# A change to a kernel

A Trainium2 kernel in raw Bass. Each change is traced through the code before it is run; then its result is given, and at the end why.

## The inputs

The reference program's inputs, by name, type and shape:

~~~text
L0_attn_hidden_states: float32 [2, 1024, 256]
L0_attn_Wq: float32 [256, 256]
L0_attn_Wk: float32 [256, 256]
L0_attn_Wv: float32 [256, 256]
L0_attn_Wo: float32 [256, 256]
L0_attn_splat_positions: float32 [16, 8, 16]
L0_attn_splat_directions: float32 [16, 8, 16]
L0_attn_splat_log_scales: float32 [16, 8]
L0_attn_splat_log_amplitudes: float32 [16, 8]
L0_attn_directional_strength: float32 []
L0_attn_position_sensitivity: float32 []
L0_attn_gsa_strength: float32 []
L0_ffn_gate_w: float32 [256, 768]
L0_ffn_up_w: float32 [256, 768]
L0_ffn_down_w: float32 [768, 256]
L0_ffn_gate_scale: float32 [768]
L0_ffn_up_scale: float32 [768]
L0_ffn_down_scale: float32 [256]
L1_attn_memory: float32 [256, 128]
L1_attn_Wq: float32 [1024, 256]
L1_attn_Wk: float32 [1024, 128]
L1_attn_Wv: float32 [1024, 128]
L1_attn_Wo: float32 [256, 1024]
L1_attn_log_beta: float32 [8]
L1_attn_g_state: float32 [256]
L1_attn_b_state: float32 [256]
L1_attn_g_mem: float32 [128]
L1_attn_b_mem: float32 [128]
L1_ffn_ln1_w: float32 [256]
L1_ffn_ln2_w: float32 [256]
L1_ffn_kv_d_w: float32 [256, 64]
L1_ffn_q_d_w: float32 [256, 64]
L1_ffn_k_u_w: float32 [64, 128]
L1_ffn_v_u_w: float32 [64, 256]
L1_ffn_q_u_w: float32 [64, 128]
L1_ffn_rope_k_w: float32 [256, 128]
L1_ffn_rope_q_w: float32 [64, 128]
L1_ffn_o_w: float32 [256, 256]
L1_ffn_sh_gate: float32 [256, 128]
L1_ffn_sh_up: float32 [256, 128]
L1_ffn_sh_down: float32 [128, 256]
L1_ffn_r_gate: float32 [7, 256, 128]
L1_ffn_r_up: float32 [7, 256, 128]
L1_ffn_r_down: float32 [7, 128, 256]
L1_ffn_router_w: float32 [256, 7]
L1_ffn_router_b: float32 [7]
~~~

## The kernel

This version passes the check below. Parts that the changes do not touch are left out, as marked.

~~~python
from collections import deque
from contextlib import ExitStack, contextmanager
from itertools import islice
import numpy as np
import concourse.bass as bass
from concourse import mybir
F32 = mybir.dt.float32
F32R = mybir.dt.float32r
BF16 = mybir.dt.bfloat16
U32 = mybir.dt.uint32
ALU = mybir.AluOpType
ACT = mybir.ActivationFunctionType
X_AXIS = mybir.AxisListType.X
P = 128
B, S, D = 2, 1024, 256
T = B * S
NT = T // P
DC = D // P
NB = T // 512
H, HD, NS = 16, 16, 8
# ... lines 21 to 28 left out
REC = 64
HALF = P // 2
STACK = HALF - 1
def f32(x):
    return x.bitcast(F32)
class Kernel:
    def __init__(self, nc, ctx, ins, out):
        self.nc, self.ctx, self.ins, self.out = nc, ctx, ins, out
# ... lines 37 to 52 left out
    def sems(self, names):
        return [self.sem(n) for n in names.split()]
    def sb(self, name, shape, dt=F32):
# ... lines 56 to 60 left out
    def ps(self, name, shape, dt=F32):
        self.n += 1
        n = int(np.prod(shape[1:]))
        t = self.scopes[-1].enter_context(self.nc.psum_tensor(f"{name}_{self.n}", [P, -(-n // 512) * 512], dt))
        dims = "abcd"[:len(shape) - 1]
        return t[:, 0:n].rearrange(f"p ({' '.join(dims)}) -> p {' '.join(dims)}",
                                   **dict(zip(dims, shape[1:]))) if len(dims) > 1 else t[:, 0:n]
# ... lines 68 to 92 left out
def products(e, out, pairs):
    last = None
    for n, (lhsT, rhs) in enumerate(pairs):
        last = e.matmul(out, lhsT, rhs, start=n == 0, stop=n == len(pairs) - 1)
    return last
def three(wh, wl, xh, xl, chunks=DC):
# ... lines 99 to 119 left out
        for half in (0, HALF):
# ... lines 121 to 127 left out
        for half in (0, HALF):
# ... lines 129 to 133 left out
        self.mean, self.var, self.half = k.sb("mean", [P, n]), k.sb("var", [P, n]), k.sb("half", [P, n])
# ... lines 135 to 138 left out
        st, mean, var, half = self.st, self.mean, self.var, self.half
# ... lines 140 to 153 left out
class FirstNorm(Stage):
    def __init__(self, k, rest, rounding):
        self.k, self.rest, self.rounding = k, rest, rounding
        self.vals, self.xh, self.xl = k.vals, k.xh, k.xl
# ... lines 158 to 162 left out
            self.pv = [k.ps("pv", [P, D]) for _ in range(2)]
# ... lines 164 to 180 left out
    def pe(self, e):
        k = self.k
        e.wait_ge(self.wvl_made, 1)
        for t in range(NT + 1):
            p = t % 2
            if t < NT:
# ... lines 187 to 189 left out
                for c in range(DC):
                    turn = e.transpose(self.pt[p][:, c, :], self.xn[p][:, c * P:(c + 1) * P], k.ident[:])
                turn.then_inc(self.turned, 1)
            if t:
                ts = slice((t - 1) * P, t * P)
# ... lines 195 to 216 left out
    def dve(self, e):
# ... lines 218 to 226 left out
        for t in range(NT + 1):
# ... lines 228 to 232 left out
            if t:
                ts = slice((t - 1) * P, t * P)
# ... lines 235 to 242 left out
class QueriesAndKeys(Stage):
# ... lines 244 to 248 left out
        self.w, self.wh, self.wl = (k.sb(n, [P, DC, 2 * D], t) for n, t in (("w", F32), ("wh", F32R), ("wl", F32R)))
        self.pos, self.dirs, self.half = (k.sb(n, [P, DC, P]) for n in ("pos", "dirs", "half"))
        self.ph, self.dh = k.sb("ph", [P, HD]), k.sb("dh", [P, HD])
# ... lines 252 to 258 left out
            self.hi, self.lo = ([[k.sb(n, [P, 512], F32R) for _ in range(DC)] for _ in range(2)] for n in ("hi", "lo"))
# ... lines 260 to 265 left out
        self.sent = [k.sem("sent") for _ in range(2 * DC)]
# ... lines 267 to 270 left out
    def sp(self, e):
        k = self.k
        for n in range(self.ROUNDS):
            i, s = n // 2, n % 2
            scratch, cols = (k.rec_q, k.rec_k)[s], slice((i % 2) * 512, (i % 2) * 512 + 512)
            for c in range(DC):
                e.wait_ge(self.lo_made, 2 * n + c + 1)
                for r, t in ((0, self.hi), (HD, self.lo)):
                    h0 = (i // 2) * H + c * 8
                    e.dma_start(scratch[h0:h0 + 8, r:r + HD, cols], f32(t[s][c][:])).then_inc(self.sent[2 * s + c], 16)
            e.wait_ge(self.f_steps, 6 * (n + 1))
            for r in range(4):
                h0 = (i // 2) * H
# ... lines 284 to 363 left out
    def dve(self, e):
# ... lines 365 to 369 left out
        def split(n):
            i, s, scale = n // 2, n % 2, (HD ** -0.5, 1.0)[n % 2]
# ... lines 372 to 399 left out
        for n in range(self.ROUNDS):
# ... lines 401 to 405 left out
            f1, f2, g, th, fs = self.f1[s], self.f2[s], self.g[s], self.th[s], self.fs[s]
# ... lines 407 to 425 left out
class SwiGLUWeights:
# ... lines 427 to 432 left out
    def scratch(self, k):
# ... lines 434 to 468 left out
class SwiGLU(Stage):
# ... lines 470 to 479 left out
            self.py = [k.ps("py", [P, D]) for _ in range(2)]
# ... lines 481 to 490 left out
    def pe(self, e):
        w = self.w
        e.wait_ge(w.scales_loaded, 48)
        for i in range(NB + 1):
            x = slice(i * 512, i * 512 + 512)
            for f in range(FC):
# ... lines 497 to 509 left out
                if i and 1 <= f <= 4:
# ... lines 511 to 514 left out
                    ts = slice((f - 1) * P, f * P)
# ... lines 516 to 571 left out
    def scale(self, e, n):
# ... lines 573 to 588 left out
        for part in self.parts:
            part.pe(e)
    def act(self, e):
        for part in self.parts:
            part.act(e)
    def dve(self, e):
        for part in self.parts:
            part.dve(e)
    def pool(self, e):
        for part in self.parts:
            part.pool(e)
    def sp(self, e):
        for part in self.parts:
# ... lines 602 to 605 left out
class AttentionOperands:
    def __init__(self, k, kinds, scope, early):
        self.early = early
        self.kinds, self.nk = kinds, len(kinds)
        self.heads = 4 // self.nk
# ... lines 611 to 618 left out
    def others(self, k):
        for _ in range(self.early, 3):
            self.qs.append(k.sb("queries", [P, 2, S], F32R))
            self.ks.append(k.sb("keys", [P, 2, S], F32R))
# ... lines 623 to 628 left out
    PARTS = 16
    def load(self, k, e, g):
        p = g % 3
        for w, (_, tile, at, first) in enumerate(self.of):
            u, q, keys = self.head(g, w), self.qs[p][:, tile, :], self.ks[p][:, tile, :]
            for t, r, src, n in ((q, 0, k.rec_q, 32), (q, 32, k.rec_q, 16), (keys, 0, k.rec_k, 16), (keys, 16, k.rec_k, 32)):
                e.dma_start(f32(t[at + r:at + r + n, :]), src[u, first:first + n, :]).then_inc(self.loaded[p], 16)
class AttentionStart(Stage):
# ... lines 637 to 639 left out
    def clear(self, e):
        t = self.t
        self.records.wait_stored(e)
        for p in range(t.early):
            e.memset(f32(t.qs[p][:]), 0.0).then_inc(self.made, 1)
            e.memset(f32(t.ks[p][:]), 1.0).then_inc(self.made, 1)
# ... lines 646 to 684 left out
class FirstMaxima:
    def __init__(self, k):
        self.k, self.ops = k, None
        self.units = [(w, chunk) for chunk in Attention.CHUNKS for w in (0, 2)]
        self.negmax, self.rows = k.sb("negmax", [P, 2, 4, QT]), k.sb("rows", [4 * QT, P], F32R)
        self.x_in, self.x_read, self.steps, self.whole, self.sent = k.sems("x_in x_read steps whole sent")
# ... lines 691 to 697 left out
    def turn(self, e):
        e.wait_ge(self.whole, 1)
        e.matmul(self.px[0:4 * QT, 0, 0:P], self.negmax[:, 0].rearrange("p w t -> p (w t)"), self.k.ident[:],
                 start=True, stop=True).then_inc(self.x_in, 1)
# ... lines 702 to 704 left out
    def row(self, e):
# ... lines 706 to 722 left out
        self.rows = [k.sb("rows", [4 * QT, P], F32R) for _ in range(2)]
# ... lines 724 to 730 left out
class Attention(Stage):
# ... lines 732 to 735 left out
        self.k, self.ops, self.t, self.records = k, operands, t, records
        self.begun, self.before = begun, 0 if begun is None else 1
        self.order = self.ORDERS[operands.nk]
        self.vals, self.heads = k.vals, k.heads
# ... lines 740 to 747 left out
    def score_steps(self):
# ... lines 749 to 753 left out
        pairs = [(head, i) for i in range(len(self.blocks)) for head in range(2)]
# ... lines 755 to 765 left out
    def schedule(self):
# ... lines 767 to 770 left out
        values = deque()
# ... lines 772 to 819 left out
        half, j = self.blocks[i]
        return block_width(half, j), j >= 4 * half
    def sp(self, e):
        k, tl, t = self.k, self.ops, self.t
# ... lines 824 to 843 left out
    def pe(self, e):
        k, tl, ops = self.k, self.t, self.ops
# ... lines 846 to 906 left out
    def act(self, e):
        tl, n = self.t, len(self.blocks)
# ... lines 909 to 923 left out
    def dve(self, e):
        tl = self.t
        places, turns, rec, most_steps = 0, 0, Steps(self.rec_steps), Steps(self.max_steps)
        for what, g, w, arg in self.units:
# ... lines 928 to 948 left out
            elif what == "turn":
# ... lines 950 to 953 left out
                part = tl.rec[turns % 2]
# ... lines 955 to 967 left out
    def pool(self, e):
        tl, n = self.t, len(self.blocks)
# ... lines 970 to 990 left out
class OutputAndMemory(Stage):
    def __init__(self, k):
        self.k = k
        self.heads = k.heads
# ... lines 995 to 1006 left out
            self.pa = [[k.ps("pa", [P, 2, D]) for _ in range(3)]]
            with k.scope():
                self.py = [k.ps("py", [P, 2, D]) for _ in range(3)]
            self.pa.append([k.ps("pa", [P, 2, D]) for _ in range(3)])
# ... lines 1011 to 1023 left out
    def pe(self, e):
        k = self.k
        def turn(t):
            e.wait_ge(self.o_made, t + 1)
            if t >= 3:
                e.wait_ge(self.added, t - 2)
            for c in range(DC):
                x = e.transpose(self.py[t % 3][:, 0, c * P:(c + 1) * P], self.o[t % 4][:, c * P:(c + 1) * P], k.ident[:])
            x.then_inc(self.turned, 1)
        def keys(h):
# ... lines 1034 to 1037 left out
            e.matmul(self.pv[:], self.wv[:, h, :], self.mt[:], start=True, stop=True).then_inc(self.k_in, 1)
# ... lines 1039 to 1068 left out
    def act(self, e):
        k = self.k
        for t in range(NT):
# ... lines 1072 to 1076 left out
            e.wait_ge(self.turned, t + 1)
            if t >= 4:
                e.wait_ge(self.y_in, t - 3)
            e.activation(self.ot[t % 4][:], self.py[t % 3][:, 0].rearrange("p (c q) -> p c q", c=DC),
                         ACT.Copy).then_inc(self.ot_made, 1)
        e.wait_ge(self.beta_halved, 1)
        def keys(h):
# ... lines 1084 to 1086 left out
            e.activation(self.kt[h % 2][:], self.pk[:], ACT.Copy, scale=self.beta[:, h:h + 1]).then_inc(self.kt_made, 1)
# ... lines 1088 to 1091 left out
        for h in range(HH):
            e.wait_ge(self.folded, h + 1)
            e.activation(k.to_scores[:, h], self.pa[h % 2][0][:], ACT.Copy).then_inc(self.a_out, 1)
            e.activation(k.again[:, h], self.pa[h % 2][1][:], ACT.Copy).then_inc(self.a_out, 1)
# ... lines 1096 to 1100 left out
    def dve(self, e):
        k = self.k
        mem, of_x, of_h = Steps(self.mem_steps), Steps(self.x_steps), Steps(self.h_steps)
        for t in range(NT):
# ... lines 1105 to 1108 left out
            if t == 14:
# ... lines 1110 to 1114 left out
                for m in range(MC):
                    e.tensor_scalar(self.mn[:, m, :], self.mem[:, m, :], self.mm.mean[:, m:m + 1], self.mm.var[:, m:m + 1],
                                    ALU.subtract, ALU.mult).then_inc(self.mem_normed, 1)
# ... lines 1118 to 1123 left out
        e.tensor_scalar(self.mt[:], self.pa[0][0][:, 0], self.gm[:], self.bm[:], ALU.mult, ALU.add).then_inc(self.mt_made, 1)
        e.wait_ge(self.added, NT)
        self.mx.start(e, k.x, of_x, [NT - 1])
        def keys(h):
# ... lines 1128 to 1130 left out
            e.tensor_copy(self.vt[h % 2][:], self.pv[:]).then_inc(self.vt_made, 1)
# ... lines 1132 to 1137 left out
        for h in range(HH):
            for t in (2 * h, 2 * h + 1):
                e.tensor_scalar(k.h[:, t, :], k.x[:, t, :], self.mx.mean[:, t:t + 1], self.mx.var[:, t:t + 1],
                                ALU.subtract, ALU.mult).then_inc(self.h_made, 1)
            e.wait_ge(self.folded, h + 1)
            e.tensor_copy(k.to_out[:, h], self.pa[h % 2][2][:]).then_inc(self.c_out, 1)
# ... lines 1144 to 1157 left out
    def pool(self, e):
        for t in range(NT):
            if t >= 4:
                e.wait_ge(self.turned, t - 3)
            e.tensor_copy(self.o[t % 4][:].rearrange("p (h d) -> p h d", h=H),
                          self.heads[:, t // QT * H:(t // QT + 1) * H, t % QT, :]).then_inc(self.o_made, 1)
class Hopfield(Stage):
# ... lines 1165 to 1174 left out
    def __init__(self, k):
# ... lines 1176 to 1196 left out
        (self.loaded, self.consts, self.tau_made, self.xn_made, self.state_in, self.xt_made, self.scored, self.s_made, self.top_made,
         self.ra_made, self.rp_made, self.ra_read, self.rp_read, self.cut_made, self.turned, self.wt_made,
         self.y_in, self.y_out, self.math) = k.sems(
            "loaded consts tau_made xn_made state_in xt_made scored s_made top_made ra_made rp_made ra_read rp_read cut_made "
            "turned wt_made y_in y_out math")
        (self.least_made, self.first_made, self.joint_made, self.first_asked, self.joint_asked, self.first_root,
         self.joint_root, self.move_made, self.next_move_made) = k.sems(
            "least_made first_made joint_made first_asked joint_asked first_root joint_root move_made next_move_made")
        self.summed, self.spread_made, self.pool_steps = k.sems("summed spread_made pool_steps")
    def tile(self, g, i):
        return 2 * (g % 4 + 4 * (g // 12)) + i
# ... lines 1208 to 1238 left out
    def sp(self, e):
        e.dma_start(self.gs[:], self.k.ins["g_state"]).then_inc(self.loaded, 16)
        e.dma_start(self.bs[:], self.k.ins["b_state"]).then_inc(self.loaded, 16)
        e.wait_ge(self.loaded, 32)
    def pe(self, e):
        e.drain()
        k = self.k
        def turn(g, q):
            n = 8 * g + q
            e.wait_ge(self.cut_made, n + 1)
            if n >= 2:
                e.wait_ge(self.wt_made, n - 1)
            if q < 2 and self.begins(g + 4):
                e.wait_ge(self.xt_made, self.tile(g + 4, q) + 1)
            for h in range(2):
                for c in range(2):
                    x = e.transpose(self.pt[n % 2][:, 2 * h + c, :], self.view(g, q)[:, h, c * P:(c + 1) * P], k.ident[:])
            x.then_inc(self.turned, 1)
# ... lines 1257 to 1310 left out
    def act(self, e):
# ... lines 1312 to 1324 left out
        def joint_root(beat):
            n, part = beat - 1, self.joint(beat)
            e.wait_ge(self.joint_asked, n)
            e.activation(self.root[1][:, part], self.y[:, part], ACT.Sqrt).then_inc(self.joint_root, 1)
        def square(g, q):
            n = 8 * g + q
            e.wait_ge(self.turned, n + 1)
            e.activation(self.view(g, q).rearrange("p h n -> p (h n)"), self.pt[n % 2][:].rearrange("p a t -> p (a t)"),
                         ACT.Square).then_inc(self.wt_made, 1)
        def scores(g, i, half):
# ... lines 1335 to 1338 left out
            e.activation(self.sw[g % 5][:, i, 4 * half:4 * half + 4, :], self.pss[n % 2][:], ACT.Copy).then_inc(self.s_made, 1)
# ... lines 1340 to 1372 left out
    def pool(self, e):
# ... lines 1374 to 1382 left out
        def state(g):
            for i in range(2):
# ... lines 1385 to 1387 left out
                e.tensor_scalar(self.xn[n % 2][:], k.h[:, n, :], k.hop_mean[:, n:n + 1], k.hop_scale[:, n:n + 1],
                                ALU.subtract, ALU.mult).then_inc(self.xn_made, 1)
# ... lines 1390 to 1407 left out
        def spread(g):
            e.wait_ge(self.summed, g + 1)
# ... lines 1410 to 1427 left out
    def start(self, e, g):
        e.wait_ge(self.top_made, 16 * (g + 1))
        e.tensor_tensor_scan(self.sums[:].rearrange("p h n -> p (h n)"), self.carry[:],
                             self.top[g % 4][:].rearrange("p h n -> p (h n)"), 0.0, ALU.mult,
                             ALU.add).then_inc(self.summed, 1)
# ... lines 1433 to 1462 left out
    def joint_step(self, e, beat, step, read_a, read_p):
        n, part, now, then = beat - 1, self.joint(beat), beat % 2, 1 - beat % 2
        rounds, later = slice(1 + part.start, 1 + part.stop), slice(2 + part.start, 2 + part.stop)
        def values(par, which):
            return self.st[par][:, which].rearrange("p r q (h s) -> p r (q h) s", h=2)
# ... lines 1468 to 1521 left out
    def dve(self, e):
# ... lines 1523 to 1568 left out
        for beat in self.beats():
# ... lines 1570 to 1589 left out
                largest(w, 0, 1, joint)
            if 0 in rounds:
                moments(rounds[0], 0, joint)
            finish(joint)
            for tile in self.ADDS_LATE.get(beat, ()):
                result(*tile)
            late = self.first_step(e, rounds[0], step, self.bn_a, self.bn_p) if 0 in rounds else iter(())
            if w is not None:
                largest(w, 1, 0, late)
                largest(w, 1, 1, late)
# ... lines 1600 to 1613 stand in the diff
            self.lo = {n: k.sb(n + "l", shape, F32R) for n, _, shape in self.names}
            self.cos, self.sin, self.ln1 = k.sb("cos", [P, S]), k.sb("sin", [P, S]), k.sb("ln1", [P, DC])
            self.xn = [k.sb("xn", [P, D]) for _ in range(8)]
            self.xh, self.xl = ([k.sb(n, [P, DC, 512], F32R) for _ in range(2)] for n in ("xh", "xl"))
            self.dh, self.dl = ([k.sb(n, [P, 512], F32R) for _ in range(2)] for n in ("dh", "dl"))
            self.ta, self.tb = ([k.sb(n, [P, 512]) for _ in range(2)] for n in ("ta", "tb"))
            self.pt = [k.ps("pt", [P, DC, P]) for _ in range(2)]
            self.pd = k.ps("pd", [P, 512])
            self.pa, self.pb = [k.ps("pa", [P, 512]) for _ in range(2)], [k.ps("pb", [P, 512]) for _ in range(2)]
# ... lines 1623 to 1632 stand in the diff
    def sp(self, e):
        k, ops = self.k, self.operands
        e.dma_start(self.ln1[:], k.ins["ln1_w"]).then_inc(self.ln_loaded, 16)
# ... lines 1636 to 1649 stand in the diff
                e.wait_ge(self.cleared, 2)
                ops.load(k, e, 0)
        for g in range(1, ops.early):
            e.wait_ge(self.cleared, 2 * (g + 1))
            ops.load(k, e, g)
    def wait_stored(self, e):
        for n in range(4):
# ... lines 1657 to 1664 stand in the diff
            if t >= 2:
                e.wait_ge(self.xl_made, DC * (t - 1))
            for c in range(DC):
                x = e.transpose(self.pt[t % 2][:, c, :], self.xn[t % 8][:, c * P:(c + 1) * P], k.ident[:])
            x.then_inc(self.turned, 1)
# ... lines 1670 to 1699 stand in the diff
        latents(0)
        for i in range(NB):
            more = i + 1 < NB
            if more:
                turn(4 * i + 4)
                turn(4 * i + 5)
# ... lines 1706 to 1724 stand in the diff
        def high(t):
# ... lines 1726 to 1732 stand in the diff
        def norm(t):
            if t >= 8:
                e.wait_ge(self.turned, t - 7)
            e.activation(self.xn[t % 8][:], k.h[:, t, :], ACT.Copy, scale=k.rms[:, t:t + 1]).then_inc(self.xn_by_act, 1)
        def values(i, t):
            u = 4 * i + t
            e.wait_ge(self.v_in, u + 1)
            e.activation(self.vals[:, u:u + 1, :, 0:HD], self.pv[:].rearrange("p (o h d) -> p o h d", o=1, h=H),
                         ACT.Copy).then_inc(self.v_out, 1)
# ... lines 1742 to 1756 stand in the diff
            high(t)
        e.wait_ge(self.wd_loaded, 16)
        e.activation(self.hi["wd"][:], self.raw["wd"][:], ACT.Copy).then_inc(self.hi_made, 1)
        latents(0)
        e.wait_ge(self.w_loaded, 16 * (len(self.names) - 1))
        for n, _, _ in self.names[1:]:
            e.activation(self.hi[n][:], self.raw[n][:], ACT.Copy).then_inc(self.hi_made, 1)
        e.wait_ge(self.vals_clear, 2)
# ... lines 1765 to 1790 stand in the diff
            i, ts = t // 4, slice(t % 4 * P, (t % 4 + 1) * P)
            e.wait_ge(self.xh_made, DC * (t + 1))
            for c in range(DC):
                e.scalar_tensor_tensor(self.xl[i % 2][:, c, ts], self.pt[t % 2][:, c, :], self.ln1[:, c:c + 1],
                                       f32(self.xh[i % 2][:, c, ts]), ALU.mult, ALU.subtract).then_inc(self.xl_made, 1)
# ... lines 1796 to 1815 stand in the diff
        for t in range(4):
            low(t)
        for m, (n, _, _) in enumerate(self.names):
            e.wait_ge(self.hi_made, m + 1)
            e.tensor_tensor(self.lo[n][:], self.raw[n][:], f32(self.hi[n][:]), ALU.subtract).then_inc(self.lo_made, 1)
            if m == 0:
                latents(0)
        e.wait_ge(self.rope_loaded, 32)
        for i in range(NB):
            more = i + 1 < NB
            if more:
# ... lines 1827 to 1846 stand in the diff
        e.memset(self.vals[:], 0.0).then_inc(self.vals_clear, 1)
        e.wait_ge(self.vals_clear, 1)
        e.memset(self.vals[:, :, :, HD:HD + 1], 1.0).then_inc(self.vals_clear, 1)
        def clear(g, keys):
            tile = (ops.qs, ops.ks)[keys][g]
# ... lines 1852 to 1863 stand in the diff
        self.k = k
        self.xh, self.xl = k.xh, k.xl
        self.heads = k.heads
        with k.scope():
            self.wo = k.sb("wo", [P, DC, D])
            self.g, self.u = k.sb("g", [P, DC, NE * P]), k.sb("u", [P, DC, NE * P])
            self.gh, self.gl, self.uh, self.ul = (k.sb(n, [P, DC, NE * P], F32R) for n in ("gh", "gl", "uh", "ul"))
            self.dw = k.sb("dw", [P, NE, D])
            self.dh, self.dl = (k.sb(n, [P, NE, D], F32R) for n in ("dh", "dl"))
# ... lines 1873 to 1875 left out
            self.xs = [k.sb("xs", [P, DC, P]) for _ in range(4)]
# ... lines 1877 to 1883 left out
            with k.scope():
                self.o = [k.sb("o", [P, D]) for _ in range(NT)]
                self.ot = [k.sb("ot", [P, DC, P]) for _ in range(4)]
                self.po = [k.ps("po", [P, 2, D]) for _ in range(4)]
                self.pt = [k.ps("pt", [P, DC, P]) for _ in range(2)]
                self.pl = [k.ps("pl", [P, 64]) for _ in range(2)]
            self.zh, self.zl = ([k.sb(n, [P, 512], F32R) for _ in range(3)] for n in ("zh", "zl"))
            self.pg, self.pu = [k.ps("pg", [P, 512]) for _ in range(2)], [k.ps("pu", [P, 512]) for _ in range(2)]
            self.py = [k.ps("py", [P, D]) for _ in range(4)]
        (self.wo_loaded, self.small_loaded, self.loaded, self.dw_loaded, self.o_made, self.o_turned, self.ot_made,
         self.o_in, self.added, self.stats, self.var_made, self.squares, self.root_made, self.rms_made, self.xn_made,
         self.turned, self.xh_made, self.xl_made, self.xs_made, self.logits_in, self.logits_out, self.hi_made,
         self.lo_made, self.steps, self.sig_made, self.gate_in, self.up_in, self.silu_made, self.fused, self.h_added,
         self.y_in, self.y_read, self.dh_made, self.dl_made, self.zh_made, self.zl_made, self.shared) = k.sems(
            "wo_loaded small_loaded loaded dw_loaded o_made o_turned ot_made o_in added stats var_made squares root_made "
            "rms_made xn_made turned xh_made xl_made xs_made logits_in logits_out hi_made lo_made steps sig_made gate_in "
            "up_in silu_made fused h_added y_in y_read dh_made dl_made zh_made zl_made shared")
    def sp(self, e):
        k = self.k
        e.dma_start(self.wo[:], k.ins["lat_o"]).then_inc(self.wo_loaded, 16)
        for tile, name in ((self.ln2, "ln2_w"), (self.rb, "router_b"), (self.rw, "router_w")):
            e.dma_start(tile[:], k.ins[name]).then_inc(self.small_loaded, 16)
        for tile, name in ((self.g, "moe_gate"), (self.u, "moe_up")):
            e.dma_start(tile[:], k.ins[name]).then_inc(self.loaded, 16)
        e.dma_start(self.dw[:], k.ins["moe_down"]).then_inc(self.dw_loaded, 16)
    def steps_before(self):
        return range(NT + self.LOGITS)
    def pe(self, e):
        k = self.k
        def turn(t):
            e.wait_ge(self.o_made, t + 1)
            if t >= 4:
                e.wait_ge(self.added, t - 3)
            for c in range(DC):
                x = e.transpose(self.po[t % 4][:, 0, c * P:(c + 1) * P], self.o[t][:, c * P:(c + 1) * P], k.ident[:])
            x.then_inc(self.o_turned, 1)
# ... lines 1920 to 1922 left out
        for u in self.steps_before():
# ... lines 1924 to 1931 left out
            if 0 <= t < NT:
# ... lines 1933 to 1937 left out
                x.then_inc(self.turned, 1)
# ... lines 1939 to 1950 left out
        def down(m):
# ... lines 1952 to 1954 left out
            if m < NE:
                e.wait_ge(self.dl_made, n + 1)
            for t in range(4):
                ts = slice(t * P, (t + 1) * P)
                if m:
                    e.wait_ge(self.y_read, 4 * (m - 1) + t + 1)
                products(e, self.py[t][:], [(zh[:, ts], self.dh[:, n, :]), (zh[:, ts], self.dl[:, n, :]),
                                            (zl[:, ts], self.dh[:, n, :])]).then_inc(self.y_in, 1)
# ... lines 1963 to 1979 left out
    def act(self, e):
        k = self.k
        for u in self.steps_before():
            t = u
            if t < NT:
# ... lines 1985 to 1987 left out
                e.activation(self.ot[t % 4][:], self.po[t % 4][:, 0].rearrange("p (c q) -> p c q", c=DC),
                             ACT.Copy).then_inc(self.ot_made, 1)
# ... lines 1990 to 1993 left out
            if 0 <= b < NT // 4 and u % 4 == 3:
                e.wait_ge(self.rms_made, b + 1)
                for t in range(4 * b, 4 * b + 4):
                    if t >= 8:
                        e.wait_ge(self.turned, t - 7)
                    e.activation(self.xn[t % 8][:], k.h[:, t, :], ACT.Copy, scale=k.rms[:, t:t + 1]).then_inc(self.xn_made, 1)
            t = u - self.TURN
            if 0 <= t < NT:
                if t == 0:
                    e.wait_ge(self.small_loaded, 48)
                e.wait_ge(self.turned, t + 1)
                for c in range(DC):
                    e.activation(self.xh[:, c, t * P:(t + 1) * P], self.pt[t % 2][:, c, :], ACT.Copy,
                                 scale=self.ln2[:, c:c + 1]).then_inc(self.xh_made, 1)
            if u == 5 or u == 8:
                e.wait_ge(self.loaded, 32)
                hi, raw = (self.gh, self.g) if u == 5 else (self.uh, self.u)
                e.activation(hi[:], raw[:], ACT.Copy).then_inc(self.hi_made, 1)
        e.wait_ge(self.dw_loaded, 16)
        e.activation(self.dh[:], self.dw[:], ACT.Copy).then_inc(self.dh_made, 1)
        logits = self.probs[:, :, 0:NR]
        e.wait_ge(self.logits_out, NT)
        e.activation(logits, logits, ACT.Exp, scale=-1.0).then_inc(self.sig_made, 1)
        for m in range(NB * NE):
# ... lines 2018 to 2025 left out
            e.activation(self.zh[m % 3][:], self.hz[m % 3][:], ACT.Copy).then_inc(self.zh_made, 1)
# ... lines 2027 to 2059 left out
    def dve(self, e):
# ... lines 2061 to 2066 left out
        for u in self.steps_before():
# ... lines 2068 to 2086 left out
            if 0 <= t < NT:
                e.wait_ge(self.xh_made, DC * (t + 1))
                for c in range(DC):
                    e.scalar_tensor_tensor(self.xl[:, c, t * P:(t + 1) * P], self.pt[t % 2][:, c, :], self.ln2[:, c:c + 1],
                                           f32(self.xh[:, c, t * P:(t + 1) * P]), ALU.mult,
                                           ALU.subtract).then_inc(self.xl_made, 1)
# ... lines 2093 to 2099 left out
        def down(m):
# ... lines 2101 to 2131 left out
    def pool(self, e):
        k = self.k
        for t in range(NT):
            e.tensor_copy(self.o[t][:].rearrange("p (h d) -> p h d", h=H),
                          self.heads[:, t // QT * H:(t // QT + 1) * H, t % QT, :]).then_inc(self.o_made, 1)
        for m, (lo, raw, hi) in enumerate(((self.gl, self.g, self.gh), (self.ul, self.u, self.uh))):
            e.wait_ge(self.hi_made, m + 1)
            for n in range(NE):
                w = slice(n * P, (n + 1) * P)
                e.tensor_tensor(lo[:, :, w], raw[:, :, w], f32(hi[:, :, w]), ALU.subtract).then_inc(self.lo_made, 1)
        for t in range(NT):
# ... lines 2143 to 2146 left out
            e.tensor_tensor(self.xs[t % 4][:], f32(self.xh[:, :, x]), f32(self.xl[:, :, x]), ALU.add).then_inc(self.xs_made, 1)
        def low(m):
            e.wait_ge(self.zh_made, m + 1)
            if m >= 3:
                e.wait_ge(self.y_in, 4 * (m - 2))
            e.tensor_tensor(self.zl[m % 3][:], self.hz[m % 3][:], f32(self.zh[m % 3][:]), ALU.subtract).then_inc(self.zl_made, 1)
        def add(t):
            e.tensor_tensor(k.x[:, t, :], k.x[:, t, :], k.h[:, t, :], ALU.add).then_inc(self.h_added, 1)
        def low_down(n):
            e.tensor_tensor(self.dl[:, n, :], self.dw[:, n, :], f32(self.dh[:, n, :]), ALU.subtract).then_inc(self.dl_made, 1)
        e.wait_ge(self.dh_made, 1)
# ... lines 2158 to 2180 left out
def stages(k):
    first = k.used()
    k.rec_q = k.nc.dram_tensor("rec_q", [B * H, REC, S], F32, kind="Internal").ap()
    k.rec_k = k.nc.dram_tensor("rec_k", [B * H, REC, S], F32, kind="Internal").ap()
    k.x = k.sb("x", [P, NT, D])
    k.vals = k.sb("vals", [P, NT, H, 32])
    place = k.vals[:].rearrange("p t h d -> p (t h d)")
    k.h, half = place[:, 0:NT * D].rearrange("p (t d) -> p t d", t=NT), place[:, NT * D:]
    k.hop_mean, k.hop_scale, k.rms = k.sb("hop_mean", [P, NT]), k.sb("hop_scale", [P, NT]), k.sb("rms", [P, NT])
    out = [Constants(k)]
    with ExitStack() as kept:
        with k.scope():
            k.blend = k.sb("blend", [P, 4, 4])
            opening = FirstMaxima(k)
            with ExitStack() as held:
                with k.scope():
                    k.xh, k.xl = k.sb("xh", [P, DC, T], F32R), k.sb("xl", [P, DC, T], F32R)
                    weights = SwiGLUWeights(k)
                    with k.scope():
                        weights.scratch(k)
                        rest = QueriesAndKeys(k, weights)
# ... lines 2202 to 2206 left out
                k.heads = k.sb("heads", [P, B * H, QT, HD])
# ... lines 2208 to 2216 left out
    k.heads = half.rearrange("p (u t d) -> p u t d", u=B * H, t=QT)
    with k.scope() as layer:
        k.vals = k.sb("vals", [P, NT, H, 32])
# ... lines 2220 to 2266 left out
def layout(a):
    f = {n: np.asarray(v, np.float32) if np.ndim(v) == 0 else np.asarray(v) for n, v in a.items()}
    def rows(w):
        return w.reshape(-1, P, w.shape[1]).transpose(1, 0, 2)
    def spread(v, n=P):
        return np.broadcast_to(np.asarray(v).reshape(1, -1), (n, np.asarray(v).size))
    def col(v):
        return v.reshape(-1, P).T
    o = {}
    x = rows(f["L0_attn_hidden_states"].reshape(T, D))
    o["x_a"], o["x_b"] = x[:, :NT // 2], x[:, NT // 2:]
    o["wqk0"] = rows(np.concatenate([f["L0_attn_Wq"].T, f["L0_attn_Wk"].T], 1))
    o["wv0"], o["wo0"] = rows(f["L0_attn_Wv"].T), rows(f["L0_attn_Wo"].T)
    pos, dirs = f["L0_attn_splat_positions"], f["L0_attn_splat_directions"]
    for name, t in (("splat_pos", pos), ("splat_dir", dirs), ("neg_half", None)):
        m = np.zeros((D, H * NS), np.float32)
        for h in range(H):
            m[h * HD:(h + 1) * HD, h * NS:(h + 1) * NS] = -0.5 if t is None else t[h].T
        o[name] = rows(m)
    o["pos_rows"], o["dir_rows"] = pos.reshape(P, HD), dirs.reshape(P, HD)
    o["splat_scalars"] = np.concatenate(
        [f["L0_attn_splat_log_scales"].reshape(P, 1), f["L0_attn_splat_log_amplitudes"].reshape(P, 1)]
        + [spread(f["L0_attn_" + n]) for n in ("directional_strength", "position_sensitivity", "gsa_strength")], 1)
    o["gate_w"], o["up_w"], o["down_w"] = (rows(f[f"L0_ffn_{n}_w"]).reshape(P, -1) for n in ("gate", "up", "down"))
    o["gate_s"], o["up_s"] = col(f["L0_ffn_gate_scale"]), col(f["L0_ffn_up_scale"])
    o["down_s"] = spread(f["L0_ffn_down_scale"])
    o["memory"] = rows(f["L1_attn_memory"])
    o["hop_q"] = rows(f["L1_attn_Wq"])
    for n, w in (("hop_k", "Wk"), ("hop_v", "Wv")):
        o[n] = f["L1_attn_" + w].T.reshape(P, HH, P)
    o["hop_o"] = rows(f["L1_attn_Wo"].T)
    o["g_mem"], o["b_mem"] = col(f["L1_attn_g_mem"]), col(f["L1_attn_b_mem"])
    o["g_state"], o["b_state"] = col(f["L1_attn_g_state"]), col(f["L1_attn_b_state"])
    o["log_beta"] = spread(f["L1_attn_log_beta"])
    g = {n[7:]: v for n, v in f.items() if n.startswith("L1_ffn_")}
# ... lines 2302 to 2329 stand in the diff
    o["moe_down"] = np.concatenate([g["sh_down"][None], g["r_down"]]).transpose(1, 0, 2)
    o["router_w"] = rows(np.concatenate([g["router_w"], np.zeros((D, 64 - NR), np.float32)], 1))
    o["router_b"] = spread(g["router_b"])
    return {n: np.ascontiguousarray(v) for n, v in o.items()}
def kernel(**inputs):
    import concourse.bacc as bacc
    from concourse.bass_utils import run_bass_kernel_spmd
    nc = bacc.Bacc("TRN2", target_bir_lowering=False, num_devices=1)
    arrays = layout(inputs)
    ins = {n: nc.dram_tensor("in_" + n, a.shape, mybir.dt.from_np(a.dtype), kind="ExternalInput").ap()
           for n, a in arrays.items()}
    out = nc.dram_tensor("out", (P, NT, D), F32, kind="ExternalOutput").ap()
    two_layer_kernel(nc, ins, out)
    r = run_bass_kernel_spmd(nc, [{"in_" + n: a for n, a in arrays.items()}], core_ids=[0])
    return np.ascontiguousarray(r.results[0]["out"].transpose(1, 0, 2).reshape(B, S, D))
~~~

## The check

Each version is built for the chip and then run in the instruction-level simulator with its race detector on. The run must end, and the outputs must be finite and agree with the reference within bounds. A version can fail by a data race, a semaphore race, a deadlock, NaN or inf, wrong values, a read of memory that it has not written, or a refusal by the build. The simulator fills memory that was never written with NaN and refuses most reads of bytes that still belong to an earlier tile.

## Change 1, to the kernel above

~~~diff
--- before.py
+++ after.py
@@ -1600,14 +1600,14 @@
                 self.start(e, w)
         result(self.n - 1, 1)
 class LatentProjections(Stage):
-    PARTS = ((0, 0), (1, 0), (0, 1), (1, 1))
+    PLAIN_Q, PLAIN_K, TURNED_Q, TURNED_K = range(4)
+    PARTS = ((0, 0), (1, 0), (0, HD // 2), (1, HD // 2))
+    SCALES = (HD ** -0.5, 1.0, HD ** -0.5, 1.0)
     stores_go_on = True
     def __init__(self, k, operands, place):
         self.k, self.operands = k, operands
         self.vals = k.vals
-        self.names = (("wd", "lat_down", [P, DC, P]), ("qa", "lat_qa", [P, D]), ("qb", "lat_qb", [P, D]),
-                      ("kd", "lat_kd", [P, D]), ("ka", "lat_ka", [P, DC, D]), ("kb", "lat_kb", [P, DC, D]),
-                      ("vu", "lat_v", [P, D]))
+        self.names = (("wd", "lat_down", [P, DC, P]), ("lat", "lat_up", [P, 3 * P]), ("xk", "lat_rope_k", [P, DC, 2 * P]))
         with k.scope():
             self.raw = {n: k.sb(n, shape) for n, _, shape in self.names}
             self.hi = {n: k.sb(n + "h", shape, F32R) for n, _, shape in self.names}
@@ -1620,13 +1620,13 @@
             self.pt = [k.ps("pt", [P, DC, P]) for _ in range(2)]
             self.pd = k.ps("pd", [P, 512])
             self.pa, self.pb = [k.ps("pa", [P, 512]) for _ in range(2)], [k.ps("pb", [P, 512]) for _ in range(2)]
-            self.pv = k.ps("pv", [P, D])
+            self.pv = k.ps("pv", [P, 2, D])
         (self.ln_loaded, self.wd_loaded, self.w_loaded, self.rope_loaded, self.hi_made, self.lo_made, self.xn_by_dve,
          self.xn_by_act, self.turned, self.xh_made, self.xl_made, self.vals_clear, self.cleared, self.down, self.dh_made,
-         self.dl_made, self.a_in, self.b_in, self.ta_made, self.tb_made, self.summed, self.th_made, self.tl_made,
-         self.v_in, self.v_out) = k.sems(
+         self.dl_made, self.plain_in, self.a_in, self.b_in, self.ta_made, self.tb_made, self.summed, self.th_made,
+         self.tl_made, self.v_in, self.v_out) = k.sems(
             "ln_loaded wd_loaded w_loaded rope_loaded hi_made lo_made xn_by_dve xn_by_act turned xh_made xl_made vals_clear "
-            "cleared down dh_made dl_made a_in b_in ta_made tb_made summed th_made tl_made v_in v_out")
+            "cleared down dh_made dl_made plain_in a_in b_in ta_made tb_made summed th_made tl_made v_in v_out")
         self.sent = [k.sem("sent") for _ in self.PARTS]
         parts = [place[:, 512 * n:512 * n + 512].bitcast(F32R) for n in range(8)]
         self.th, self.tl = parts[:4], parts[4:]
@@ -1636,14 +1636,14 @@
         for n, src, _ in self.names:
             e.dma_start(self.raw[n][:], k.ins[src]).then_inc(self.wd_loaded if n == "wd" else self.w_loaded, 16)
         for tile, src in ((self.cos, "rope_cos"), (self.sin, "rope_sin")):
-            e.dma_start(tile[:], k.ins[src][:, 0:S]).then_inc(self.rope_loaded, 16)
+            e.dma_start(tile[:], k.ins[src]).then_inc(self.rope_loaded, 16)
         for i in range(NB):
-            for n, (s, c) in enumerate(self.PARTS):
-                scratch, h0 = (k.rec_q, k.rec_k)[s], (i // 2) * H + c * 8
+            h0, cols = (i // 2) * H, slice((i % 2) * 512, (i % 2) * 512 + 512)
+            for n, (s, row) in enumerate(self.PARTS):
+                scratch = (k.rec_q, k.rec_k)[s]
                 e.wait_ge(self.tl_made, 4 * i + n + 1)
-                for r, t in ((0, self.th), (HD, self.tl)):
-                    e.dma_start(scratch[h0:h0 + 8, r:r + HD, (i % 2) * 512:(i % 2) * 512 + 512],
-                                f32(t[n])).then_inc(self.sent[n], 16)
+                for r, t in ((row, self.th), (HD + row, self.tl)):
+                    e.dma_start(scratch[h0:h0 + H, r:r + HD // 2, cols], f32(t[n])).then_inc(self.sent[n], 16)
             if i == 1:
                 for n in range(4):
                     e.wait_ge(self.sent[n], 64)
@@ -1657,8 +1657,9 @@
             e.wait_ge(self.sent[n], 32 * NB)
     def pe(self, e):
         k, hi, lo = self.k, self.hi, self.lo
+        low, high = slice(0, HALF), slice(HALF, P)
         def turn(t):
-            if t % 8 < 4 and t < 4:
+            if t < 4:
                 e.wait_ge(self.xn_by_dve, t + 1)
             else:
                 e.wait_ge(self.xn_by_act, t - 3)
@@ -1670,30 +1671,53 @@
         def xs(i, w, c0):
             return three(lambda a: hi[w][:, a, c0:c0 + P], lambda a: lo[w][:, a, c0:c0 + P],
                          lambda a: self.xh[i % 2][:, a, :], lambda a: self.xl[i % 2][:, a, :])
-        def lat(i, w, c0):
+        def ups(i, half, c0):
             dh, dl = self.dh[i % 2], self.dl[i % 2]
-            return [(hi[w][:, c0:c0 + P], dh[:]), (lo[w][:, c0:c0 + P], dh[:]), (hi[w][:, c0:c0 + P], dl[:])]
+            wh, wl = hi["lat"][half, c0:c0 + P], lo["lat"][half, c0:c0 + P]
+            return [(wh, dh[half, :]), (wl, dh[half, :]), (wh, dl[half, :])]
+        def rows_of_values(i, t):
+            ts, dh, dl = slice(t * P, (t + 1) * P), self.dh[i % 2], self.dl[i % 2]
+            vh, vl = hi["lat"][low, P:3 * P], lo["lat"][low, P:3 * P]
+            return [(dh[low, ts], vh), (dh[low, ts], vl), (dl[low, ts], vh)]
+        def beside(out, pairs, other, others):
+            for n, ((a, b), (c, d)) in enumerate(zip(pairs, others)):
+                x = e.matmul(out, a, b, start=n == 0, stop=n == 2)
+                y = e.matmul(other, c, d, start=n == 0, stop=n == 2)
+            return x, y
         def latents(i):
             e.wait_ge(self.xl_made, DC * 4 * (i + 1))
             if i:
                 e.wait_ge(self.dl_made, i)
             products(e, self.pd[:], xs(i, "wd", 0)).then_inc(self.down, 1)
-        def part(i, n):
-            s, c = self.PARTS[n]
-            m, c0 = 4 * i + n, c * P
-            if m >= 2:
-                e.wait_ge(self.ta_made, m - 1)
-            products(e, self.pa[m % 2][:],
-                     xs(i, "ka", c0) + lat(i, "kd", c0) if s else lat(i, "qa", c0)).then_inc(self.a_in, 1)
-            if m >= 2:
-                e.wait_ge(self.tb_made, m - 1)
-            products(e, self.pb[m % 2][:], xs(i, "kb", c0) if s else lat(i, "qb", c0)).then_inc(self.b_in, 1)
+        def plain(i):
+            if i:
+                e.wait_ge(self.ta_made, 2 * i)
+                e.wait_ge(self.tb_made, 2 * i)
+            q, keys = beside(self.pa[0][:], ups(i, high, 0), self.pb[0][:], ups(i, low, 0))
+            q.then_inc(self.plain_in, 1)
+            keys.then_inc(self.plain_in, 1)
+        def value_place(i, t):
+            u = 4 * i + t
+            if u >= 2:
+                e.wait_ge(self.v_out, u - 1)
+            return self.pv[:, u % 2, :]
+        def turned_q(i):
+            if i:
+                e.wait_ge(self.ta_made, 2 * i - 1)
+                e.wait_ge(self.tb_made, 2 * i - 1)
+            q, v = beside(self.pa[1][:], ups(i, high, P), value_place(i, 0), rows_of_values(i, 0))
+            q.then_inc(self.a_in, 1)
+            v.then_inc(self.v_in, 1)
+            q, v = beside(self.pb[1][:], ups(i, high, 2 * P), value_place(i, 1), rows_of_values(i, 1))
+            q.then_inc(self.b_in, 1)
+            v.then_inc(self.v_in, 1)
+        def turned_k(i):
+            e.wait_ge(self.th_made, 4 * i + 2)
+            e.wait_ge(self.tl_made, 4 * i + 2)
+            products(e, self.pa[0][:], xs(i, "xk", 0)).then_inc(self.a_in, 1)
+            products(e, self.pb[0][:], xs(i, "xk", P)).then_inc(self.b_in, 1)
         def values(i, t):
-            ts, dh, dl = slice(t * P, (t + 1) * P), self.dh[i % 2], self.dl[i % 2]
-            if i or t:
-                e.wait_ge(self.v_out, 4 * i + t)
-            products(e, self.pv[:], [(dh[:, ts], hi["vu"][:]), (dh[:, ts], lo["vu"][:]),
-                                     (dl[:, ts], hi["vu"][:])]).then_inc(self.v_in, 1)
+            products(e, value_place(i, t), rows_of_values(i, t)).then_inc(self.v_in, 1)
         for t in range(4):
             turn(t)
         e.wait_ge(self.lo_made, 1)
@@ -1706,19 +1730,16 @@
             if i == 0:
                 e.wait_ge(self.lo_made, len(self.names))
             e.wait_ge(self.dl_made, i + 1)
-            part(i, 0)
+            plain(i)
             if more:
                 turn(4 * i + 6)
-            values(i, 0)
+            turned_q(i)
             if more:
                 turn(4 * i + 7)
-            part(i, 1)
-            values(i, 1)
-            part(i, 2)
+            turned_k(i)
             values(i, 2)
             if more:
                 latents(i + 1)
-            part(i, 3)
             values(i, 3)
     def act(self, e):
         k = self.k
@@ -1726,7 +1747,7 @@
             i, ts = t // 4, slice(t % 4 * P, (t % 4 + 1) * P)
             e.wait_ge(self.turned, t + 1)
             if t % 4 == 0 and i >= 2:
-                e.wait_ge(self.b_in, 4 * (i - 1))
+                e.wait_ge(self.b_in, 2 * (i - 1))
             for c in range(DC):
                 e.activation(self.xh[i % 2][:, c, ts], self.pt[t % 2][:, c, :], ACT.Copy,
                              scale=self.ln1[:, c:c + 1]).then_inc(self.xh_made, 1)
@@ -1737,20 +1758,24 @@
         def values(i, t):
             u = 4 * i + t
             e.wait_ge(self.v_in, u + 1)
-            e.activation(self.vals[:, u:u + 1, :, 0:HD], self.pv[:].rearrange("p (o h d) -> p o h d", o=1, h=H),
+            e.activation(self.vals[:, u:u + 1, :, 0:HD], self.pv[:, u % 2:u % 2 + 1, :].rearrange("p o (h d) -> p o h d", h=H),
                          ACT.Copy).then_inc(self.v_out, 1)
         def latents(i):
             e.wait_ge(self.down, i + 1)
             if i >= 2:
-                e.wait_ge(self.b_in, 4 * (i - 1))
+                e.wait_ge(self.b_in, 2 * (i - 1))
                 e.wait_ge(self.v_in, 4 * (i - 1))
             e.activation(self.dh[i % 2][:], self.pd[:], ACT.Copy).then_inc(self.dh_made, 1)
         def part(i, n):
-            e.wait_ge(self.summed, 4 * i + n + 1)
+            if n in (self.PLAIN_Q, self.PLAIN_K):
+                e.wait_ge(self.plain_in, 2 * i + n + 1)
+                from_ = (self.pa[0], self.pb[0])[n]
+            else:
+                e.wait_ge(self.summed, 2 * i + n - 1)
+                from_ = self.ta[n - self.TURNED_Q]
             if i:
                 e.wait_ge(self.sent[n], 32 * i)
-            e.activation(self.th[n], self.ta[n % 2][:], ACT.Copy,
-                         scale=1.0 if self.PARTS[n][0] else HD ** -0.5).then_inc(self.th_made, 1)
+            e.activation(self.th[n], from_[:], ACT.Copy, scale=self.SCALES[n]).then_inc(self.th_made, 1)
         e.wait_ge(self.ln_loaded, 16)
         for t in range(4):
             norm(4 + t)
@@ -1765,26 +1790,28 @@
         for i in range(NB):
             more = i + 1 < NB
             if more:
-                for t in range(3):
-                    high(4 * i + 4 + t)
+                high(4 * i + 4)
+                high(4 * i + 5)
+            part(i, self.PLAIN_Q)
+            part(i, self.PLAIN_K)
+            if more:
+                high(4 * i + 6)
             values(i, 0)
+            values(i, 1)
             if more:
                 high(4 * i + 7)
-            part(i, 0)
-            values(i, 1)
             if i + 2 < NB:
                 norm(4 * i + 8)
                 norm(4 * i + 9)
-            part(i, 1)
+            part(i, self.TURNED_Q)
             values(i, 2)
             if more:
                 latents(i + 1)
-            part(i, 2)
             if i + 2 < NB:
                 norm(4 * i + 10)
                 norm(4 * i + 11)
             values(i, 3)
-            part(i, 3)
+            part(i, self.TURNED_K)
     def dve(self, e):
         k = self.k
         def low(t):
@@ -1796,20 +1823,19 @@
         def latents(i):
             e.wait_ge(self.dh_made, i + 1)
             e.tensor_tensor(self.dl[i % 2][:], self.pd[:], f32(self.dh[i % 2][:]), ALU.subtract).then_inc(self.dl_made, 1)
-        def turned(i, n):
-            m, x = 4 * i + n, slice((i % 2) * 512, (i % 2) * 512 + 512)
+        def turned(i, s):
+            m, x = 2 * i + s, slice((i % 2) * 512, (i % 2) * 512 + 512)
             e.wait_ge(self.a_in, m + 1)
-            if m >= 2:
-                e.wait_ge(self.th_made, m - 1)
-                e.wait_ge(self.tl_made, m - 1)
-            e.tensor_tensor(self.ta[m % 2][:], self.pa[m % 2][:], self.cos[:, x], ALU.mult).then_inc(self.ta_made, 1)
+            if i:
+                e.wait_ge(self.tl_made, 4 * (i - 1) + self.TURNED_Q + s + 1)
+            e.tensor_tensor(self.ta[s][:], self.pa[1 - s][:], self.cos[:, x], ALU.mult).then_inc(self.ta_made, 1)
             e.wait_ge(self.b_in, m + 1)
-            e.tensor_tensor(self.tb[m % 2][:], self.pb[m % 2][:], self.sin[:, x], ALU.mult).then_inc(self.tb_made, 1)
+            e.tensor_tensor(self.tb[s][:], self.pb[1 - s][:], self.sin[:, x], ALU.mult).then_inc(self.tb_made, 1)
         def rest(i, n):
-            m = 4 * i + n
-            e.wait_ge(self.th_made, m + 1)
-            e.scalar_tensor_tensor(self.tl[n], self.ta[m % 2][:], 1.0 if self.PARTS[n][0] else HD ** -0.5,
-                                   f32(self.th[n]), ALU.mult, ALU.subtract).then_inc(self.tl_made, 1)
+            from_ = (self.pa[0], self.pb[0], self.ta[0], self.ta[1])[n]
+            e.wait_ge(self.th_made, 4 * i + n + 1)
+            e.scalar_tensor_tensor(self.tl[n], from_[:], self.SCALES[n], f32(self.th[n]), ALU.mult,
+                                   ALU.subtract).then_inc(self.tl_made, 1)
         for t in range(4):
             e.tensor_scalar(self.xn[t][:], k.h[:, t, :], k.rms[:, t:t + 1], None, ALU.mult).then_inc(self.xn_by_dve, 1)
         e.wait_ge(self.ln_loaded, 16)
@@ -1827,20 +1853,19 @@
                 low(4 * i + 4)
                 low(4 * i + 5)
             if i:
-                rest(i - 1, 3)
+                rest(i - 1, self.TURNED_K)
+            rest(i, self.PLAIN_Q)
+            rest(i, self.PLAIN_K)
+            if more:
+                low(4 * i + 6)
             turned(i, 0)
             if more:
-                low(4 * i + 6)
                 low(4 * i + 7)
             turned(i, 1)
-            rest(i, 0)
-            turned(i, 2)
-            rest(i, 1)
+            rest(i, self.TURNED_Q)
             if more:
                 latents(i + 1)
-            turned(i, 3)
-            rest(i, 2)
-        rest(NB - 1, 3)
+        rest(NB - 1, self.TURNED_K)
     def pool(self, e):
         ops = self.operands
         e.wait_ge(self.xn_by_dve, 4)
@@ -1852,12 +1877,12 @@
             e.memset(f32(tile[:]), float(keys)).then_inc(self.cleared, 1)
         clear(0, 0)
         clear(0, 1)
-        for m in range(4 * NB):
+        for m in range(2 * NB):
             e.wait_ge(self.ta_made, m + 1)
             e.wait_ge(self.tb_made, m + 1)
             e.tensor_tensor(self.ta[m % 2][:], self.ta[m % 2][:], self.tb[m % 2][:], ALU.add).then_inc(self.summed, 1)
-            if 6 <= m < 6 + 2 * (ops.early - 1):
-                clear(1 + (m - 6) // 2, m % 2)
+            if 2 <= m < 2 + 2 * (ops.early - 1):
+                clear(1 + (m - 2) // 2, m % 2)
 class OutputAndExperts(Stage):
     TURN, LOGITS = 9, 11
     def __init__(self, k):
@@ -2302,28 +2327,18 @@
     R, LAT = HD // 2, D // 4
     o["ln1_w"], o["ln2_w"] = col(g["ln1_w"]), col(g["ln2_w"])
     o["lat_down"] = rows(np.concatenate([g["kv_d_w"], g["q_d_w"]], 1))
-    def heads(w, plain):
-        m = np.zeros((w.shape[0], H, HD), np.float32)
-        m[:, :, (0 if plain else R):(R if plain else HD)] = w.reshape(-1, H, R)
-        return m.reshape(-1, D)
     def swapped(w):
         return w.reshape(-1, H, 2, R // 2)[:, :, ::-1].reshape(-1, H * R)
-    qa = np.zeros((w := P, H, HD), np.float32)
-    qa[LAT:, :, :R], qa[LAT:, :, R:] = g["q_u_w"].reshape(-1, H, R), g["rope_q_w"].reshape(-1, H, R)
-    o["lat_qa"] = qa.reshape(P, D)
-    o["lat_qb"] = np.concatenate([np.zeros((LAT, D), np.float32), heads(swapped(g["rope_q_w"]), False)])
-    o["lat_kd"] = np.concatenate([heads(g["k_u_w"], True), np.zeros((LAT, D), np.float32)])
-    o["lat_ka"], o["lat_kb"] = rows(heads(g["rope_k_w"], False)), rows(heads(swapped(g["rope_k_w"]), False))
-    o["lat_v"] = np.concatenate([g["v_u_w"], np.zeros((LAT, D), np.float32)])
+    of_q = np.concatenate([g["q_u_w"], g["rope_q_w"], swapped(g["rope_q_w"])], 1)
+    o["lat_up"] = np.concatenate([np.concatenate([g["k_u_w"], g["v_u_w"]], 1), of_q])
+    o["lat_rope_k"] = rows(np.concatenate([g["rope_k_w"], swapped(g["rope_k_w"])], 1))
     o["lat_o"] = rows(g["o_w"])
     freq = (1.0 / np.float32(10000.0) ** (np.arange(0, R, 2, dtype=np.float32) / np.float32(R))).astype(np.float32)
     ang = np.outer(np.arange(S, dtype=np.float32), freq).astype(np.float32)
     ang = np.concatenate([ang, ang], 1)
-    cos, sin = np.ones((HD, S), np.float32), np.zeros((HD, S), np.float32)
-    cos[R:] = np.cos(ang).T
-    sin[R:] = np.sin(ang).T
-    sin[R:R + R // 2] *= -1
-    o["rope_cos"], o["rope_sin"] = np.tile(cos, (8, B)), np.tile(sin, (8, B))
+    cos, sin = np.cos(ang).T, np.sin(ang).T
+    sin = np.concatenate([-sin[:R // 2], sin[R // 2:]])
+    o["rope_cos"], o["rope_sin"] = np.tile(cos, (H, 1)), np.tile(sin, (H, 1))
     for n in ("gate", "up"):
         w = np.concatenate([g["sh_" + n][None], g["r_" + n]])
         o["moe_" + n] = w.reshape(NE, DC, P, P).transpose(2, 1, 0, 3).reshape(P, DC, NE * P)
~~~

### Trace

1. The hunks, in order:
   - `PARTS`, `SCALES`, `names`: seven weight tiles become three, `wd`, `lat`, `xk`.
   - `pv` grows from `[P, D]` to `[P, 2, D]`; new semaphore `plain_in`.
   - `sp`: rope tables loaded whole; each part is stored as 16 heads by 8 rows.
   - `pe`: 64-row matmuls in `beside`; new `plain`, `value_place`, `turned_q`, `turned_k`; two turned parts per block on `a_in`/`b_in`.
   - `act`: waits on `b_in` rescaled, `values` reads half `u % 2` of `pv`, `part` reads `pa[0]`, `pb[0]` or `ta`.
   - `dve`: `turned` and `rest` renumbered.
   - `pool`: 8 sums instead of 16, clears from m=2.
   - `layout`: `lat_up`, `lat_rope_k`, half-height rope tables tiled 16 times.

2. Shapes. R is 8 and LAT is 64. `lat_up` has rows 0–63 of 128+256=384 columns and rows 64–127 of 3·128=384, matching `[P, 3 * P]`. `lat_rope_k` through `rows` gives [128,2,256], matching `xk`. The rope tables are 8 rows tiled by 16, thus [128,1024], matching `[P, S]`. `lat_down` puts the kv latents first, so `low` selects kv and `high` selects q. Partition h·8+r goes to `scratch[h0:h0+H, row+r]`; rows 0–7 and 8–15 take the high parts and 16–23 and 24–31 the low ones. Every row of the old 32-row record is still written. These agree.

3. Are the weights ready? `w_loaded` is awaited at 16·2=32, `hi_made` reaches 3, `lo_made` reaches 3, and PE waits for `len(self.names)` before `plain(0)`. Closed.

4. Are the row tiles legal? `beside` pairs partitions 64–127 for both operands with 0–63 for both. In `plain` the outputs are `pa[0]` and `pb[0]`; in `turned_q` they are `pa[1]`/`pv` and `pb[1]`/`pv`. `ps` rounds each to 512 fp32, so these are different banks within each pair. The `pv` writes of both pairs come from the low row tile. The PSUM page of the Trainium skill forbids different row tiles in one bank together; that does not occur here. Banks: pt 2, pd 1, pa 2, pb 2, pv 1, in all 8, the limit.

5. Is `pa[0]` or `pb[0]` overwritten early? Block 0: the plain result is read by ACT `part` 0 and 1, then by DVE `rest` 0 and 1. `turned_k(0)` waits `th_made` 2 and `tl_made` 2, which exactly these supply. Block 1: `plain(1)` waits `ta_made` 2 and `tb_made` 2, the reads of `turned(0,1)`. At i=3 it waits 6 and 6. `turned_q(1)` waits for 1 of each, the reads of `pa[1]`, `pb[1]`; at i=3 for 5. DVE's plain read follows ACT's through `th_made`, so these banks are not shared at one time either.

6. `ta` and `tb`. `turned(1,0)` waits `tl_made` 3. The DVE order of increments is PQ, PK, TQ, then TK in the next trip, so 3 means TQ of block 0, which follows `th_made` 3, which follows `summed` 1, the pool's read of `tb[0]`. `turned(1,1)` waits 4, TK of block 0. Pool uses m%2, equal to s. Closed by this chain.

7. `xh` and `dh` reuse. Block 2 overwrites slot 0: `high(8)` waits `b_in` 2, the end of `turned_k(0)`; `latents(2)` also waits `v_in` 4. For block 3 the values are 4 and 8. The PE's `plain` and `turned_q` precede these in order. `dl` is behind `dh_made`. Ordered.

8. Deadlock, first trip. PE: turn 4, turn 5, plain, turn 6, turned_q, turn 7, turned_k. ACT: high 4, high 5, part 0, part 1, high 6, values 0, values 1, high 7. DVE: low 4, low 5, rest 0, rest 1, low 6, turned 0, low 7, turned 1. PE's turn 6 needs low 4, turn 7 needs low 5; `turned_k` needs rest 1, which needs part 1, which needs `plain_in` 2. No cycle. Then DVE turned 1 needs `a_in` 2 from `turned_k`, and `latents(1)` on PE needs low 7, issued before turned 1. Middle trip i=1: `rest(0,3)` needs `th_made` 4, the last act of ACT's trip 0, on `summed` 2; ACT's `part(1,0)` needs `sent[0]` 32, already possible. Last trip i=3: `more` is false, `turned_k(3)` waits 14 and 14, and `rest(3,3)` waits `th_made` 16. SP at i=1 waits 64 on each `sent`, the two stores of each of two blocks, then `cleared` 2 from before the pool loop. It advances.

9. Pool clears: m=2,3 clears set 1 and, for a larger `early`, m=4,5 set 2. All are below 8, so the `cleared` counts are reached. The body of `clear` is partly left out, but its indices are unchanged in form.

10. Now `pv`. `ps("pv", [P, 2, D])` holds 2·256=512 fp32, 2 KiB, exactly one bank. `value_place` waits only `if u >= 2: e.wait_ge(self.v_out, u - 1)`. For u=0 and u=1 there is no wait at all. In `turned_q(0)`, the third low matmul into `pv[:, 0]` raises `v_in` to 1; PE then issues the `pb[1]` group and three matmuls into `pv[:, 1]`. ACT's `values(0, 0)` waits `v_in` 1 and reads `pv[:, 0]`. Does anything hold the second group until that read ends? Between them on PE stand only `q.then_inc` and `v.then_inc`, no wait.

11. The same question at u=2: PE waits `v_out` 1, so only the read of u=0 is finished; ACT may be reading u=1 in half 1 while PE writes half 0. At u=4, `v_out` 3 leaves the read of u=3 open; at u=15, `v_out` 14 leaves u=14 open. The former code waited `v_out` at 4·i+t, the full u, before each write. The addresses are disjoint, and no byte is overwritten unread. But the PSUM page says a TensorE write and a ScalarE read in one bank and quadrant collide even at disjoint columns, raise `PSUM_COLLISION`, and that guarding must be by bank × quadrant. Both accesses span all 128 partitions, hence all four quadrants.

12. Could `start=True` on the second half spoil the first? It clears bits, not data, and the first group has already taken its last matmul. Values survive that. The hazard is only the simultaneous access.

13. Weighing: operands, counts and reuse of the other buffers hold, and no cycle appears. The unordered PE write and ACT read of the `pv` bank exists for all neighbouring pairs of u, beginning with u=0 and 1. A check that treats the bank as the unit should report it first; only one comparing byte ranges would let it through. The forecast is a PSUM bank conflict.

Verdict before the run: it fails with a data race (chance of passing: 22 in 100).

### Result

The version failed with a data race.

~~~text
PsumBankConflict: PSUM bank conflict (core 0): Activation READ(pv_445) and the earlier PE WRITE(pv_445) both use PSUM bank 7, partitions 0-31, and nothing orders them: the earlier instruction is PE instruction #5480 and engine Activation is only synchronized with PE instructions through #5474.
Prior Instruction I-8144 :  PE Matmult out=[dt.float32@pv_445_set+256:[[512, 128], [1, 256]]] in=[dt.float32r@lath_410_set+128:[[384, 64], [1, 256]], dt.float32r@dl_432_set+128:[[512, 64], [1, 128]]] start_tensor_calc=False stop_tensor_calc=True tile_size=(64, 128) tile_position=(0, 0)  update:S[exps_made_90]++1
Current Instruction I-16985 : ACT Activation wait:S[exps_made_90]>=1 out=[dt.float32@vals_396_set:[[8192, 128], [32, 16], [1, 16]]] in=[dt.float32@pv_445_set:[[512, 128], [1, 256]], 0, 1, 0] func=ActivationFunctionType.Copy  update:S[wl_made_89]++1
~~~

## Trying a fix

Steps 10 and 11 found it: Activation reads `pv_445` once `exps_made_90` (`v_in`) reaches 1, while PE #5480 writes offset 256 of bank 7; only #5474 is ordered. `value_place` must wait for every earlier read, `v_out` at `u`; with all eight banks taken, separating the halves is impossible.

~~~diff
--- before.py
+++ after.py
@@ -1699,6 +1699,6 @@
         def value_place(i, t):
             u = 4 * i + t
-            if u >= 2:
-                e.wait_ge(self.v_out, u - 1)
+            if u:
+                e.wait_ge(self.v_out, u)
             return self.pv[:, u % 2, :]
         def turned_q(i):
~~~

Each write to the `pv` bank now follows the read of the preceding value tile, whichever half it uses. The new risk is a deadlock inside `turned_q`: its second pair waits for `values(i, 0)`, which needs only the first pair's `v_in` and `high(4 * i + 6)`, whose transpose precedes `turned_q`. Later waits have similar earlier sources. The other printed PSUM counts agree; a hidden fault or an out-of-bounds value remains possible. Chance of passing: 88 in 100.

The patched version passed the check.

The pass confirms that waiting `v_out` to `u` closes the bank fault without a deadlock in the simulator; the patched version was not run on a chip. It cures the fault, but gives up overlapping one half's write with the other's read, and in `turned_q` holds back the `pb[1]` group too. `[P, 2, D]` could return to `[P, D]`.

"separating the halves is impossible" is too strong: another tile could give up or share a bank. "needs only the first pair's `v_in` and `high(4 * i + 6)`" is false: both plain `part` calls precede `values(i, 0)` on ACT, and at i=3 there is no `high`.

## Why change 1 failed

The PSUM page of the Trainium skill decides the case: a TensorE write and a ScalarE read in one bank and quadrant at once collide even at disjoint columns. Before the change, the wait on `self.v_out` for `4 * i + t` put every earlier read ahead of each write.

A chip would be at risk too: by that page an overlap raises `PSUM_COLLISION`, and colliding reads mostly return wrong data (not run).

The trace in hindsight. The trace's forecast was right. Steps 10 and 11 decided it: two halves in one bank, a wait one short, and the rule by bank.

Step 11 is false where it says "`v_out` 3 leaves the read of u=3 open". Before `turned_q(1)`, `turn(10)` waits `xl_made` for DC * 9. That needs `low(8)` and so `high(8)`, which ACT issues after `values(0, 3)`; ACT is strict FIFO. The u=3 read is closed there.

Step 13's "for all neighbouring pairs of u" is therefore false: 3 to 4 and, through `turn(14)`, 7 to 8 are ordered. The pair 11 to 12 has no such turn and stays open in the failing version. The patched version orders all of them by its own count.

Step 9 is false where it says that the body of `clear` is partly left out: its `tile =` line stands in the listing and its `memset` in the diff. Its counts hold. The result settles step 13's doubt whether the checker compares banks or byte ranges.

To carry over. When a PSUM tile is split into alternating halves of one 2 KiB bank and the reuse wait is loosened by one, check that every write of one half is still ordered, by that wait or by another chain, against the other engine's read of the other half in the same quadrants.
